# A change to a kernel

A Trainium2 kernel in raw Bass. Each change is traced through the code before it is run; then its result is given, and at the end why.

## The inputs

From the reference program:

~~~python
kernel_name = 'mk_gnn_preln_d4_gnn_r16_60fa2c'
~~~

The reference program's inputs, by name, type and shape:

~~~text
x: float32 [6250, 16]
src: int32 [206250]
dst: int32 [206250]
edge_attr_16: float32 [206250, 16]
edge_attr_8: float32 [206250, 8]
edge_type_90: int32 [206250]
L0_gnn_W1: float32 [16, 32]
L0_gnn_b1: float32 [32]
L0_gnn_W2: float32 [32, 16]
L0_gnn_b2: float32 [16]
L1_gnn_W_msg: float32 [16, 256]
L1_gnn_b_msg: float32 [256]
L1_gnn_W_attn: float32 [16, 256]
L1_gnn_b_attn: float32 [256]
L2_gnn_Ws: float32 [16, 16]
L2_gnn_Wa: float32 [1, 48]
L2_gnn_weight: float32 [30, 16, 16]
L2_gnn_w_comp: float32 [90, 30]
L3_gnn_root_w: float32 [16, 16]
L3_gnn_root_b: float32 [16]
L3_gnn_edge_w: float32 [8, 256]
L3_gnn_edge_b: float32 [256]
~~~

## The kernel

This version passes the check below. Parts that the changes do not touch are left out, as marked.

~~~python
import concourse.bass as bass
from concourse import mybir
from contextlib import ExitStack
N, E, F = 6250, 206250, 16
P = 125
C = E // P
J = N // P
R = 90
NB = 30
D8 = 8
BL = 50
NBL = C // BL
HALF = (NBL - 1) // 2
B1 = 10
NB1 = C // B1
THIRD = NB1 // 3
GROUPS = (3, 3, 3, 1)
SUB = 33
SUBW = C // SUB
MAXES = 2 * B1 - 1
CH = F * F
ROW = 3 * CH
AR = 35200
KX = 6 * F + 3
TW = F + 1
K9 = D8 + 1
PW = F * K9
BIG = 1e38
FAR = 1.0e6
EPS = 1e-5
NARROW = ("conv1", "conv2", "rel", "nn")
WIDTH = {"conv1": F, "conv2": F, "rel": 2 * F, "nn": F}
GROW = {"conv1": F, "conv2": F, "rel": TW, "nn": PW}
PICKED = NARROW
ROOTS = ("deg", "ln1", "ln2", "ln3", "ln4")
PARTS = 3
LANES = 8
NG = (J + LANES - 1) // LANES
Q4 = 4
CHUNKS = {"conv1": (3, 3), "conv2": (4, 3), "rel": (3, 3), "nn": (3, 3)}
NQ = {L: sum(c) for L, c in CHUNKS.items()}
XP = {L: Q4 * n for L, n in NQ.items()}
NP = {L: BL - n for L, n in XP.items()}
TRI = 3
NTRI = XP["nn"] // TRI
NPAIR = XP["rel"] // 2
HC = XP["rel"] // 2
PUTS = {"conv1": 1, "conv2": 1, "rel": 2, "nn": 0}
QW = Q4 * P
def graph_layers(nc, A, out):
    f32, i32, bf16, fp16 = mybir.dt.float32, mybir.dt.int32, mybir.dt.bfloat16, mybir.dt.float16
    ALU, ACT, AX = mybir.AluOpType, mybir.ActivationFunctionType, mybir.AxisListType
    X = AX.X
    ctx = ExitStack()
    with ctx:
        def sb(name, shape, dt=f32):
            return ctx.enter_context(nc.sbuf_tensor(name, shape, dt))
        def dram(name, shape, dt=f32):
            return nc.dram_tensor(name, shape, dt).ap()
        sems = {}
        def S(name):
            if name not in sems:
                sems[name] = ctx.enter_context(nc.semaphore(name))
            return sems[name]
        def pooled(L):
            return NP[L]
        def total(L, key):
            nq = NQ[L]
            codes = 48 if L == "rel" else 32
            return {"g0": 16 * pooled(L) * (HALF + 1), "g1": 16 * pooled(L) * HALF,
                    "r0": 16 * (HALF + 1), "r1": 16 * HALF, "run": NBL, "hg": 16, "hs": 16,
                    "ns": 16 * J, "merged": 1, "tt": 1, "cs": 1, "cb": 1,
                    "code0": codes * (HALF + 1), "code1": codes * HALF, "tb": 1,
                    "oh": 2 * NBL, "acc": nq * NBL, "mk": nq * NBL,
                    "sum": nq * NBL, "put": PUTS[L] * NBL}[key]
        def upto(L, key, value):
            return value + sum(total(M, key) for M in NARROW[:NARROW.index(L)])
# ... lines 78 to 99 left out
        ident = sb("ident", [128, 128])
# ... lines 101 to 114 left out
        TB = sb("TB", [P, PARTS, J * F], bf16)
# ... lines 116 to 124 left out
        arena = sb("arena", [128, AR])
        def ar(a, n):
            return arena[0:P, a:a + n]
        SR = ar(22400, 2 * BL * 2 * F)
        EA = ar(25600, 2 * BL * F)
        def one_hots(L, ats):
            return [ar(at, NG * q * QW // 2).bitcast(bf16).rearrange("p (g c) -> p g c", g=NG)
                    for at, q in zip(ats, CHUNKS[L])]
        def codes(L, ats):
            return [arena[:, at:at + XP[L] * P // 2].bitcast(fp16) for at in ats]
        def masks(at):
            return arena[:, at:at + 3 * QW].rearrange("p (s c) -> p s c", s=3)
        GC = ar(0, 2 * BL * F).rearrange("p (s t w) -> p s t w", s=2, t=BL)
        GR = ar(0, 2 * NP["rel"] * TW).rearrange("p (s t w) -> p s t w", s=2, t=NP["rel"])
        HW = ar(900, BL * TW).rearrange("p (t w) -> p t w", t=BL)
        HS = ar(1760, 2 * XP["rel"] * TW).rearrange("p (s t w) -> p s t w", s=2, t=XP["rel"])
        TR2 = ar(4940, HC * CH)
        OT = [arena[0:R, at:at + HC * P // 2].bitcast(bf16) for at in (8012, 8762)]
        TI = [arena[:, at:at + XP["rel"] * P // 2].bitcast(fp16) for at in (30100, 31600)]
        GN = ar(0, 2 * NP["nn"] * PW).rearrange("p (s t w) -> p s t w", s=2, t=NP["nn"])
        GB = {"conv1": GC, "conv2": GC, "rel": GR, "nn": GN}
# ... lines 146 to 149 left out
        V = ar(2580, BL * TW)
        MR = V[:, 0:BL * F].rearrange("p (t c) -> p t c", t=BL)
        SC2 = V[:, BL * F:BL * TW]
        TM = ar(8988, XP["nn"] * PW)
        MN = ar(12444, BL * F).rearrange("p (t c) -> p t c", t=BL)
        E9 = ar(13244, 2 * BL * K9).rearrange("p (s t k) -> p s t k", s=2, k=K9)
        OH = {"conv1": one_hots("conv1", (7250, 16000)), "conv2": one_hots("conv2", (7250, 16000)),
              "rel": one_hots("rel", (9520, 14770)), "nn": one_hots("nn", (14144, 27200))}
        PI = {"conv1": codes("conv1", (27200, 28950)), "conv2": codes("conv2", (27200, 28950)),
              "rel": codes("rel", (20020, 25600)), "nn": codes("nn", (19394, 20894))}
        LI = {"conv1": codes("conv1", (30700, 32450)), "conv2": codes("conv2", (30700, 32450)),
              "rel": codes("rel", (27100, 28600)), "nn": codes("nn", (24000, 32450))}
        MK = {"conv1": masks(1600), "conv2": masks(1600), "rel": masks(3440), "nn": masks(7488)}
        o = 0
        XS = ar(o, 3 * B1 * ROW).rearrange("p (s a t c) -> p s a t c", s=3, a=3, t=B1); o += 3 * B1 * ROW
        GH = ar(o, 3 * B1 * F).rearrange("p (s t f) -> p s t f", s=3, t=B1); o += 3 * B1 * F
        XT = arena[0:KX, o:o + 3 * B1 * P // 2].bitcast(bf16).rearrange("p (s c) -> p s c", s=3); o += 3 * B1 * P // 2
        W6 = arena[0:KX, o:o + CH].bitcast(bf16); o += CH
        KR = ar(o, 3 * 2 * B1).rearrange("p (s t k) -> p s t k", s=3, k=2); o += 6 * B1
        neg = ar(o, P); o += P
        DC = ar(o, CH); o += CH
        SC = ar(o, 2 * CH).rearrange("p (a c) -> p a c", a=2); o += 2 * CH
        CT = arena[:, o:o + 6 * P].rearrange("p (a c) -> p a c", a=6); o += 6 * P
        YT = arena[:, o:o + 6 * 126].rearrange("p (a c) -> p a c", a=6); o += 6 * 126
        FT = arena[:, o:o + 4 * P].rearrange("p (a c) -> p a c", a=4); o += 4 * P
        CB = ar(o, ROW); o += ROW
        HG = ar(o, ROW); o += ROW
        HM = ar(o, 3 * CH).rearrange("p (a c) -> p a c", a=3); o += 3 * CH
        W1F = arena[0:F + 1, o:o + 2 * CH]; o += 2 * CH
        W1R = arena[0:F + 1, o:o + 2 * CH]; o += 2 * CH
        W1B = arena[0:F + 1, o:o + 3 * CH].bitcast(bf16).rearrange("p (a c) -> p a c", a=3); o += 3 * CH
        assert o <= AR, o
        NODE = ar(0, 2 * 5 * ROW).rearrange("p (s j c) -> p s j c", s=2, j=5)
        o = 0
        dsti = ar(o, C).bitcast(i32); o += C
        prevd = ar(o, C).bitcast(i32); o += C
        typi = ar(o, C).bitcast(i32); o += C
        wide = ar(o, J * P); o += J * P
# ... lines 188 to 196 left out
        CQ = 15
# ... lines 198 to 200 left out
        TR = arena[0:P, 0:4 * R * TW].rearrange("p (s c) -> p s c", s=4)
        TP = arena[0:P, 0:J * (PW + F)].rearrange("p (j c) -> p j c", j=J)
        HT32 = arena[0:2 * F, 0:J * P]
        XN = ar(8000, J * 48).bitcast(bf16).rearrange("p (j k) -> p j k", k=6 * F)
        NT6 = arena[0:6 * F, 10500:10500 + J * P // 2].bitcast(bf16)
        WR6 = arena[0:6 * F, 13700:13700 + R * TW // 2].bitcast(bf16)
        WRB = arena[0:F, 14500:14500 + 3 * R * TW // 2].bitcast(bf16).rearrange("p (a c) -> p a c", a=3)
        NS = ar(20000, J * 2 * F)
        nodeT = arena[0:F, 22000:22000 + J * P]
        PS = ctx.enter_context(nc.psum_tensor("PS", [128, 4096], f32))
# ... lines 211 to 227 left out
        def nodes(t):
            return t.rearrange("(p j) f -> p (j f)", p=P)
        def edges(t):
            return t.rearrange("(p c) -> p c", p=P)
        def edges_w(t):
            return t.rearrange("(p c) f -> p (c f)", p=P)
        def flat(t):
            return t.rearrange("p j f -> p (j f)")
        ea16 = edges_w(A["edge_attr_16"])
        ea8 = edges_w(A["edge_attr_8"])
        def blocks(step, half, fori):
            step(0, 0, 0, True)
            step(1, 1, 0, True)
            with fori(1, half) as k:
                step(2 * k, 0, k, False)
                step(2 * k + 1, 1, k, False)
            step(2 * half, 0, half, False)
        def lagged(step, half, fori):
            step(0, 0, 0, True, None)
            step(1, 1, 0, True, (0, 0, 0, True))
            step(2, 0, 1, False, (1, 1, 0, True))
            with fori(1, half - 1) as k:
                step(2 * k + 1, 1, k, False, (2 * k, 0, k, False))
                step(2 * k + 2, 0, k + 1, False, (2 * k + 1, 1, k, False))
            step(2 * half - 1, 1, half - 1, False, (2 * half - 2, 0, half - 1, False))
            step(2 * half, 0, half, False, (2 * half - 1, 1, half - 1, False))
        def wide_dma(eng, to, of, sem):
            for a, b in ((0, 112), (112, P)):
                eng.dma_start(to[a:b], of[a:b]).then_inc(S(sem), 16)
        def triples(step, fori):
            for s in range(3):
                step(s, s, 0, True)
            with fori(1, THIRD) as k:
                for s in range(3):
                    step(3 * k + s, s, k, False)
        block = ctx.enter_context(nc.Block())
        @block.sync
        def _(sp):
# ... lines 266 to 350 left out
            for n, part in enumerate((0, 1, 2, 0, 1, 0)):
                sp.dma_start(W6[n * F:(n + 1) * F, :], W1B[0:F, part, :]).then_inc(S("l_w6"), 16)
            for part in range(3):
                sp.dma_start(W6[6 * F + part:6 * F + part + 1, :], W1B[F:F + 1, part, :]).then_inc(S("l_w6"), 16)
            sp.wait_ge(S("wrel"), 1)
            sp.dma_start(d_w.rearrange("a r o -> r a o"), small[0:R, 640:896].rearrange("r (a o) -> r a o", a=F))\
# ... lines 357 to 365 left out
            sp.wait_ge(S("x6_1"), 16 * (5 * HALF + 2))
            def features(b, s):
                sp.dma_start(XT[:, s, :], d_x6[:, bass.ds(b * (B1 * P), B1 * P)]).then_inc(S(f"soft_x{s}"), 16)
            def flags(b, s):
                sp.dma_start(KR[:, s], edges_w(d_kr)[:, bass.ds(b * (2 * B1), 2 * B1)].rearrange("p (t k) -> p t k", k=2))\
                    .then_inc(S(f"soft_k{s}"), 16)
            def put(b, s, a, t, n):
                wide_dma(sp, edges_w(d_soft[a])[:, bass.ds(b * (B1 * CH) + t * CH, n * CH)],
                         XS[:, s, a, t:t + n, :].rearrange("p t c -> p (t c)"), f"soft_s{s}")
            def store(b, s, done):
                sp.wait_ge(S("soft_sum"), (B1 - 1) * b + B1 // 2)
                put(b, s, 1, 0, B1 // 2)
                put(b, s, 2, 0, B1 // 2)
                put(b, s, 0, 0, B1)
                sp.wait_ge(S("soft_done"), done)
                put(b, s, 1, B1 // 2, B1 // 2)
                put(b, s, 2, B1 // 2, B1 // 2)
            def soft(b, s, k, first, last=False):
                if not last:
                    if not first or s == 2:
                        sp.wait_ge(S("soft_mm"), 4 * (b - 1))
                    features(b + 1, (s + 1) % 3)
                if not first:
                    sp.wait_ge(S("soft_done"), b - 2)
                flags(b, s)
                if not first or s == 2:
                    store(b - 2, (s + 1) % 3, b - 1)
            features(0, 0)
            for s in range(3):
                soft(s, s, 0, True)
            with sp.Fori(1, THIRD - 1) as k:
                for s in range(3):
                    soft(3 * k + s, s, k, False)
            for s in range(3):
                soft(NB1 - 3 + s, s, THIRD - 1, False, s == 2)
            store(NB1 - 2, 1, NB1 - 1)
            store(NB1 - 1, 2, NB1)
            sp.wait_ge(S("wk_parts"), 3)
            for n, part in enumerate((0, 1, 2, 0, 1, 0)):
                sp.dma_start(WR6[n * F:(n + 1) * F, :], WRB[:, part, :]).then_inc(S("l_w6"), 16)
            for j in range(J):
# ... lines 407 to 421 left out
        def _(gp):
            gp.memset(prevd[0:1, 0:1], -1)
            gp.memset(head_pos[:, :], 0).then_inc(S("pw"), 1)
            gp.iota(qi[:, :], pattern=[[1, J]], base=0, channel_multiplier=J).then_inc(S("iota"), 1)
            gp.memset(ident[:, :], 0.0).then_inc(S("id"), 1)
            gp.wait_ge(S("id"), 1)
            gp.affine_select(out=ident[:, :], in_=ident[:, :], compare_op=ALU.not_equal, fill=1.0,
# ... lines 429 to 431 left out
            def gather(dst, table, index, sem):
                gp.indirect_dma_start(out=dst, out_offset=None, in_=table,
                                      in_offset=bass.IndirectOffsetOnAxis(ap=index, axis=0)).then_inc(S(sem), 16)
            def scatter(table, index, src, sem):
                gp.indirect_dma_start(out=table, out_offset=bass.IndirectOffsetOnAxis(ap=index, axis=0), in_=src,
                                      in_offset=None, bounds_check=table.shape[0] - 1, oob_is_err=False).then_inc(S(sem), 16)
            gp.wait_ge(S("q1"), 1)
            gp.wait_ge(S("d_sub"), 16)
# ... lines 440 to 471 left out
            gp.wait_ge(S("tab_conv2"), 16)
            narrow("conv2")
            gp.wait_ge(S("tab_soft"), 16)
            for b in range(NB1):
                s = b % 3
                if b >= 3:
                    gp.wait_ge(S("soft_prod"), 4 * (b - 2))
                for t in range(B1):
                    gather(GH[:, s, t, :], d_feat, srci[:, b * B1 + t:b * B1 + t + 1], f"soft_g{s}")
            for s in range(3):
                gp.wait_ge(S(f"soft_s{s}"), 160 * THIRD)
            for a in range(3):
                gather(HG[:, a * CH:(a + 1) * CH], d_soft[a], head_pos[:, :], "soft_hg")
# ... lines 485 to 501 left out
        def _(act):
            def store_runs(L):
                w = WIDTH[L]
                run = edges_w(d_run[L])
                return lambda b, s: act.dma_start(run[:, bass.ds(b * (BL * w), BL * w)],
                                                  SR[:, s * BL * w:(s + 1) * BL * w]).then_inc(S(f"n_r{s}"), 16)
            act.wait_ge(S("l_dst"), 32)
            act.dma_start(first_dst[:, :], edges(A["dst"])[:, 0:1], allow_slow_non_contiguous=True).then_inc(S("l_fd"), 16)
            def root(name):
                act.wait_ge(S("root_var"), ROOTS.index(name) + 1)
                act.activation(st2[:, :], st1[:, :], ACT.Sqrt).then_inc(S("root_std"), 1)
# ... lines 513 to 520 left out
            def put(L, b, s):
                act.wait_ge(S("n_sum"), upto(L, "sum", NQ[L] * (b + 1)))
                act.activation(GC[:, s, NP[L]:BL, :], PS[0:P, 3584:3584 + XP[L] * F].rearrange("p (t f) -> p t f", f=F),
                               ACT.Copy).then_inc(S("n_put"), 1)
            def pooled_rows(b, s, k, first):
                act.wait_ge(S(f"n_g{s}"), upto("rel", f"g{s}", 16 * NP["rel"] * (k + 1)))
                if not (first and s == 0):
                    act.wait_ge(S("n_run"), upto("rel", "run", b))
                act.activation(HW[:, 0:NP["rel"], :], GR[:, s], ACT.Copy).then_inc(S("n_gc"), 1)
            def put_half(b, s, first, c):
                act.wait_ge(S("n_sum"), upto("rel", "sum", NQ["rel"] * b + CHUNKS["rel"][0] * (c + 1)))
                if not first:
                    act.wait_ge(S("n_run"), upto("rel", "run", b - 1))
                act.activation(HS[:, s, c * HC:(c + 1) * HC, :],
                               PS[0:P, 3584 + c * HC * TW:3584 + (c + 1) * HC * TW].rearrange("p (t f) -> p t f", f=TW),
                               ACT.Copy).then_inc(S("n_put"), 1)
            def edge_rows(b, s, k, first):
                act.wait_ge(S(f"ea_{s}"), 16 * (HALF + 1 - s) + 16 * (k + 1))
                if not first:
                    act.wait_ge(S("n_run"), upto("nn", "run", b - 1))
                act.activation(E9[:, s, :, 0:D8], EA[:, s * BL * D8:(s + 1) * BL * D8].rearrange("p (t k) -> p t k", k=D8),
                               ACT.Copy).then_inc(S("n_e9"), 1)
            def x6_out(b, s, k, first, g):
                i = 5 * s + g
                act.wait_ge(S("x6_tr"), 5 * b + g + 1)
                if not first or i >= 2:
                    act.wait_ge(S(f"x6_{i % 2}"), 80 * k + 16 * (i // 2))
                bank = PS[0:KX, (i % 2) * 1024:(i % 2) * 1024 + B1 * 64].bitcast(bf16)\
                    .rearrange("p (t c) -> p t c", t=B1)
                act.activation(X6T[:, i % 2, :].rearrange("p (t c) -> p t c", t=B1), bank[:, :, 0:P],
                               ACT.Copy).then_inc(S("x6_ev"), 1)
                act.wait_ge(S("x6_ev"), 5 * b + g + 1)
                act.dma_start(d_x6[:, bass.ds(b * (BL * P) + g * (B1 * P), B1 * P)], X6T[:, i % 2, :])\
                    .then_inc(S(f"x6_{i % 2}"), 16)
            def picked(L):
                store = store_runs(L)
                x6 = L == "conv1"
                def step(b, s, k, first, last):
                    if last and x6:
                        x6_out(*last, 0)
                    if L == "rel" and last:
                        pooled_rows(*last)
                        put_half(last[0], last[1], last[3], 1)
                    if L == "rel":
                        put_half(b, s, first, 0)
                    elif L == "nn":
                        edge_rows(b, s, k, first)
                    elif last:
                        if not last[3]:
                            act.wait_ge(S("n_run"), upto(L, "run", b - 2))
                        put(L, last[0], last[1])
                    if last and x6:
                        for g in (1, 2, 3, 4):
                            x6_out(*last, g)
                    if last:
                        act.wait_ge(S("n_run"), upto(L, "run", last[0] + 1))
                        store(last[0], last[1])
                if L == "nn":
                    act.wait_ge(S("n_tb"), upto(L, "tb", 1))
                lagged(step, HALF, act.Fori)
                if L == "rel":
                    pooled_rows(NBL - 1, 0, HALF, False)
                    put_half(NBL - 1, 0, False, 1)
                elif L != "nn":
                    act.wait_ge(S("n_run"), upto(L, "run", NBL - 2))
                    put(L, NBL - 1, 0)
                if x6:
                    for g in range(5):
                        x6_out(NBL - 1, 0, HALF, False, g)
                act.wait_ge(S("n_run"), upto(L, "run", NBL))
                store(NBL - 1, 0)
# ... lines 592 to 594 left out
            for n in range((J + 3) // 4):
                act.wait_ge(S("t1"), n + 1)
                w = min(4, J - 4 * n) * P
                act.activation(nodeT[:, n * 500:n * 500 + w], PS[0:F, (n % 2) * 512:(n % 2) * 512 + w],
                               ACT.Copy).then_inc(S("t1_ev"), 1)
            act.wait_ge(S("l_w"), 16 * 10)
            for n in range((J + 3) // 4):
                act.wait_ge(S("hid"), n + 1)
                w = min(4, J - 4 * n) * P
                act.activation(HT32[:, n * 500:n * 500 + w], PS[0:2 * F, 1024 + (n % 2) * 512:1024 + (n % 2) * 512 + w],
                               ACT.Relu, bias=b1c[:, 0:1]).then_inc(S("hid_ev"), 1)
            picked("conv2")
            root("ln2")
            def soft(b, s, k, first):
                for n in range(6):
                    act.wait_ge(S("soft_diff"), 6 * b + n + 1)
                    bank = PS[0:P, (6 + n % 2) * 512:(7 + n % 2) * 512]
                    if n < 5:
                        t = B1 - 2 - 2 * n
                        act.activation(XS[:, s, 1, t:t + 2, :], bank.rearrange("p (t c) -> p t c", t=2), ACT.Exp)\
                           .then_inc(S("soft_exp"), 1)
                    else:
                        act.activation(DC, bank[:, 0:CH], ACT.Exp, bias=KR[:, s, 0, 0:1]).then_inc(S("soft_exp"), 1)
            act.wait_ge(S("h_soft"), 1)
            triples(soft, act.Fori)
            act.wait_ge(S("cd"), 2)
            act.activation(FT[:, :, :], FT[:, :, :], ACT.Exp).then_inc(S("ce"), 1)
            act.wait_ge(S("hd"), 1)
            act.activation(HM[:, 0:2, :], HM[:, 0:2, :], ACT.Exp).then_inc(S("he"), 1)
            root("ln3")
            for n in range((J + 7) // 8):
# ... lines 626 to 628 left out
                act.activation(NT6[:, 8 * n * P:(8 * n + w) * P].rearrange("p (j c) -> p j c", c=P), bank[:, 0:w, 0:P],
                               ACT.Copy).then_inc(S("t2_ev"), 1)
            for j in range(J):
                for n in range(2):
# ... lines 633 to 640 left out
            for n in range((J + 3) // 4):
                act.wait_ge(S("t3"), n + 1)
                w = min(4, J - 4 * n) * P
                act.activation(nodeT[:, n * 500:n * 500 + w], PS[0:F, (n % 2) * 512:(n % 2) * 512 + w],
                               ACT.Copy).then_inc(S("t3_ev"), 1)
            for n in range((J + 2) // 3):
                act.wait_ge(S("nn_mm"), n + 1)
# ... lines 648 to 652 left out
            act.wait_ge(S("nn_ev"), (J + 2) // 3)
            act.activation(tmp2[:, :, :], TP[:, :, PW:PW + F], ACT.Copy).then_inc(S("nn_rows"), 1)
            picked("nn")
        @block.tensor
        def _(pe):
# ... lines 658 to 660 left out
            pe.wait_ge(S("bnd"), 1)
            pe.matmul(PS[0:P, 0:P], ones[0:1, 0:P], small[0:1, 400:400 + P], start=True, stop=True).then_inc(S("bnd_b"), 1)
            pe.wait_ge(S("code"), 1)
            for n, t in enumerate((pval, lval, tval)):
# ... lines 665 to 673 left out
            pe.matmul(PS[0:F, 512:515], small[0:F, 0:F], small[0:F, 16:19], start=True, stop=True)
            pe.matmul(PS[0:P, 1024:1024 + F], carryT[0:F, 0:P], small[0:F, 0:F], start=True, stop=True).then_inc(S("gate_v"), 1)
            pe.wait_ge(S("wa"), 2)
            pe.matmul(PS[0:P, 1536:1536 + F], carryT[0:F, 0:P], small[0:F, 0:F], start=True, stop=True)
            pe.matmul(PS[:, 3584:3585], foldt[:, :], small[0:F, 20:21], start=True, stop=True).then_inc(S("gate_v"), 1)
            pe.transpose(PS[0:NB, 2048:2048 + R], small[0:R, 32:32 + NB], ident[0:R, 0:R]).then_inc(S("wct"), 1)
            pe.wait_ge(S("wct_c"), 1)
            pe.matmul(PS[0:R, 2560:2560 + F * F], small[0:NB, 480:480 + R], small[0:NB, 64:64 + F * F],
                      start=True, stop=True).then_inc(S("wrel_p"), 1)
            pe.wait_ge(S("diag"), 1)
            pe.matmul(PS[:, 3072:3072 + P], ones[0:P, :], diag[:, :], start=True, stop=True).then_inc(S("run_p"), 1)
            pe.wait_ge(S("setup"), 1)
            def carries(L, slot):
                w = WIDTH[L]
                pe.wait_ge(S("n_run"), upto(L, "run", NBL))
                tail = SR[:, slot * BL * w:(slot + 1) * BL * w].rearrange("p (t f) -> p t f", f=w)[:, BL - 1, :]
                pe.transpose(PS[0:w, 3072:3072 + P], tail, ident[0:P, 0:P]).then_inc(S("n_tt"), 1)
                pe.wait_ge(S("n_cs"), upto(L, "cs", 1))
                pe.transpose(PS[0:P, 3584:3584 + w], carryT[0:w, 0:P], ident[0:w, 0:w]).then_inc(S("n_cb"), 1)
            def node_transposes(sem, ready):
                pe.wait_ge(S(ready), 1)
                for n in range((J + 3) // 4):
                    if n >= 2:
                        pe.wait_ge(S(sem + "_ev"), n - 1)
                    for j in range(4 * n, min(4 * n + 4, J)):
                        ins = pe.transpose(PS[0:F, (n % 2) * 512 + (j % 4) * P:(n % 2) * 512 + (j % 4 + 1) * P],
                                           h[:, j, :], ident[0:P, 0:P])
                    ins.then_inc(S(sem), 1)
            def split_tr(b, s, k, first, g):
                i = 5 * s + g
                if g == 0:
                    pe.wait_ge(S("split"), b + 1)
                if not first or i >= 2:
                    pe.wait_ge(S("x6_ev"), 5 * b + g - 1)
                bank = PS[0:KX, (i % 2) * 1024:(i % 2) * 1024 + B1 * 64].bitcast(bf16)\
                    .rearrange("p (t c) -> p t c", t=B1)
                for t in range(B1):
                    ins = pe.transpose(bank[:, t, 0:P], X6[:, g * B1 + t, 0:KX], identb[0:P, 0:P])
                ins.then_inc(S("x6_tr"), 1)
# ... lines 713 to 760 left out
            def picked(L):
                pe.wait_ge(S("n_tb"), upto(L, "tb", 1))
                nq = NQ[L]
                def step(b, s, k, first, last):
                    for q in range(nq):
                        pick(L, b, q, not last)
                        if q >= 2:
                            sum_lanes(L, b, q - 2, not last)
                        elif last:
                            sum_lanes(L, last[0], nq - 2 + q, last[0] == 0 if isinstance(last[0], int) else False)
                        if L == "conv1" and last and q < 5:
                            split_tr(*last, q)
                        if L == "rel" and q >= 4:
                            type_weights(b, q - 4, not last)
                        elif L == "rel" and last:
                            type_weights(last[0], q + 2, last[3] and last[1] == 0)
                lagged(step, HALF, pe.Fori)
                for q in (nq - 2, nq - 1):
                    sum_lanes(L, NBL - 1, q, False)
                if L == "rel":
                    for j in (2, 3, 4, 5):
                        type_weights(NBL - 1, j, False)
# ... lines 783 to 788 left out
            for n in range((J + 3) // 4):
# ... lines 790 to 793 left out
                pe.matmul(PS[0:2 * F, 1024 + (n % 2) * 512:1024 + (n % 2) * 512 + w], w1[:, :],
                          nodeT[:, n * 500:n * 500 + w], start=True, stop=True).then_inc(S("hid"), 1)
            pe.wait_ge(S("hid_ev"), (J + 3) // 4)
            for j in range(J):
                at = 2048 + (j // 32) * 512 + (j % 32) * F
                ins = pe.matmul(PS[0:P, at:at + F], HT32[:, j * P:(j + 1) * P], w2[:, :], start=True, stop=True)
            ins.then_inc(S("conv2_in"), 1)
            picked("conv2")
            carries("conv2", 0)
            pe.wait_ge(S("l_w6"), 16 * 9)
            pe.wait_ge(S("neg"), 1)
            def products(b, s, k, which):
                if 0 in which:
                    pe.wait_ge(S(f"soft_x{s}"), 16 * (k + 1))
                for g in which:
                    if not isinstance(b, int) or 4 * b + g >= 2:
                        pe.wait_ge(S("soft_prod"), 4 * b + g - 1)
                    for n in range(GROUPS[g]):
                        bank, t = 3 * (g % 2) + n, 3 * g + n
                        ins = pe.matmul(PS[0:P, bank * 512:(bank + 1) * 512], XT[:, s, t * P:(t + 1) * P],
                                        W6[:, :], start=True, stop=True)
                    ins.then_inc(S("soft_mm"), 1)
            def soft(b, s, k, first, last=False):
                if not last:
                    products(b + 1, (s + 1) % 3, k + (s == 2), (0, 1))
                for n in range(6):
                    if n >= 4 and not last:
                        products(b + 1, (s + 1) % 3, k + (s == 2), (n - 2,))
                    pe.wait_ge(S("soft_max"), MAXES * b + min(B1 + 1 + 2 * n, MAXES))
                    if not first or 6 * s + n >= 2:
                        pe.wait_ge(S("soft_exp"), 6 * b + n - 1)
                    bank = PS[0:P, (6 + n % 2) * 512:(7 + n % 2) * 512]
                    if n < 5:
                        t = B1 - 2 - 2 * n
                        pe.matmul(bank, ident[0:P, 0:P], XS[:, s, 1, t:t + 2, :], start=True, stop=False)
                        pe.matmul(bank, neg, XS[:, s, 0, t:t + 2, :], start=False, stop=True).then_inc(S("soft_diff"), 1)
                    else:
                        pe.matmul(bank[:, 0:CH], ident[0:P, 0:P], XS[:, (s + 2) % 3, 0, B1 - 1, :], start=True, stop=False)
                        pe.matmul(bank[:, 0:CH], neg, XS[:, s, 0, 0, :], start=False, stop=True).then_inc(S("soft_diff"), 1)
            products(0, 0, 0, (0, 1, 2, 3))
            for s in range(3):
                soft(s, s, 0, True)
            with pe.Fori(1, THIRD - 1) as k:
                for s in range(3):
                    soft(3 * k + s, s, k, False)
            for s in range(3):
                soft(NB1 - 3 + s, s, THIRD - 1, False, s == 2)
            pe.wait_ge(S("soft_done"), NB1)
            for a in range(6):
                ins = pe.transpose(PS[:, (a // 4) * 512 + (a % 4) * 128:(a // 4) * 512 + (a % 4) * 128 + P],
                                   XS[:, 2, a // 2, B1 - 1, (a % 2) * 128:(a % 2 + 1) * 128], ident[0:P, 0:P])
            ins.then_inc(S("ct"), 1)
            pe.wait_ge(S("cc"), 4)
# ... lines 847 to 859 left out
            for j in range(J):
                for n in range(3):
# ... lines 862 to 867 left out
                    pe.matmul(PS[0:P, bank:bank + 510], NT6[:, j * P:(j + 1) * P], WR6[:, n * 510:(n + 1) * 510],
                              start=True, stop=True).then_inc(S("rel_mm"), 1)
            pe.wait_ge(S("rel_act"), 2 * J)
            pe.wait_ge(S("rel_evd"), J)
# ... lines 872 to 887 left out
        def _(dve):
            v = nc.vector
            count = [0]
            def link(ins):
                count[0] += 1
                ins.then_inc(S("dve"), 1)
                dve.wait_ge(S("dve"), count[0])
            def bc(ap, n):
                return ap.unsqueeze(2).broadcast_to([ap.shape[0], ap.shape[1], n])
            def mid(ap, n):
                return ap.unsqueeze(1).broadcast_to([ap.shape[0], n, ap.shape[1]])
# ... lines 899 to 1026 left out
                def own_link(i):
                    n[0] += 1
                    i.then_inc(own, 1)
                    dve.wait_ge(own, 8 * b + n[0])
# ... lines 1031 to 1046 left out
                def one_hot(b, s, k, i, lo, hi):
                    if lo == 0 and i == 0:
                        dve.wait_ge(S(f"n_code{s}"), upto(L, f"code{s}", (48 if L == "rel" else 32) * (k + 1)))
                    if lo == 0 and (not isinstance(b, int) or b > 0):
                        dve.wait_ge(S("n_acc"), upto(L, "acc", nq * (b - 1) + sum(CHUNKS[L][:i + 1])))
                    at, n = sum(CHUNKS[L][:i]) * QW, CHUNKS[L][i] * QW
                    for c in range(lo, hi):
                        ins = v.tensor_scalar(OH[L][i][:, c, :], PI[L][s][0:P, at:at + n], lane[0:P, c:c + 1], None, ALU.is_equal)
                    if hi == NG:
                        ins.then_inc(S("n_oh"), 1)
                def mask(b, s, q, start):
                    dve.wait_ge(S("n_acc"), upto(L, "acc", nq * b + q + 1))
                    if q >= 3:
                        dve.wait_ge(S("n_sum"), upto(L, "sum", nq * b + q - 2))
                    elif not start:
                        dve.wait_ge(S("n_sum"), upto(L, "sum", nq * (b - 1) + nq - 2 + (q - nq) % 3))
                    v.scalar_tensor_tensor(MK[L][:, q % 3, :], LI[L][s][:, q * QW:(q + 1) * QW], lane[:, NG:NG + 1],
                                           PS[:, 2048 + (q % 3) * 512:2048 + (q % 3) * 512 + QW],
                                           ALU.is_equal, ALU.mult).then_inc(S("n_mk"), 1)
# ... lines 1066 to 1086 left out
                def product(b, s, u):
                    if u == 0:
                        dve.wait_ge(S("n_e9"), b + 1)
                    dve.wait_ge(S("n_sum"), upto(L, "sum", nq * b + (TRI * u + TRI - 1) // Q4 + 1))
                    at = (u % 4) * 512
                    v.tensor_tensor(TM[:, u * TRI * PW:(u + 1) * TRI * PW].rearrange("p (t o k) -> p t o k", t=TRI, k=K9),
                                    PS[0:P, at:at + TRI * PW].rearrange("p (t o k) -> p t o k", t=TRI, k=K9),
                                    E9[:, s, NP[L] + u * TRI:NP[L] + (u + 1) * TRI, :].unsqueeze(2).broadcast_to([P, TRI, F, K9]),
                                    ALU.mult).then_inc(S("n_pr"), 1)
                def messages(b, s, k):
                    n, own = NP[L], S("n_dve")
                    dve.wait_ge(S("n_pr"), NPAIR * NBL + NTRI * (b + 1))
                    v.tensor_reduce(MN[:, n:BL, :], TM.rearrange("p (t o k) -> p t o k", o=F, k=K9), X, ALU.add)
                    dve.wait_ge(S(f"n_g{s}"), upto(L, f"g{s}", 16 * n * (k + 1)))
                    rows = GN[:, s].rearrange("p t (o k) -> p t o k", k=K9)
                    v.tensor_tensor(rows, rows, E9[:, s, 0:n, :].unsqueeze(2).broadcast_to([P, n, F, K9]),
                                    ALU.mult).then_inc(own, 1)
                    dve.wait_ge(own, 12 * NBL + 2 * b + 1)
                    v.tensor_reduce(MN[:, 0:n, :], rows, X, ALU.add).then_inc(own, 1)
                    dve.wait_ge(own, 12 * NBL + 2 * b + 2)
                def type_hot(b, s, c):
                    if c or not isinstance(b, int) or b > 0:
                        dve.wait_ge(S("n_w"), NPAIR * (b - 1) + NPAIR // 2 * (c + 1)) if not isinstance(b, int) or b > 0 else None
                    v.tensor_scalar(OT[c][:, :], TI[s][0:R, c * HC * P:(c + 1) * HC * P], lane[0:R, 0:1], None, ALU.is_equal)\
                        .then_inc(S("n_ot"), 1)
# ... lines 1112 to 1125 left out
                def fold_inputs(b, c):
                    dve.wait_ge(S("n_pr"), NPAIR * b + NPAIR // 2 * (c + 1))
                    at = NP["rel"] + c * HC
                    v.tensor_reduce(HW[:, at:at + HC, 0:F], TR2.rearrange("p (t o i) -> p t o i", o=F, i=F), X, ALU.add)\
                        .then_inc(S("n_dve"), 1)
                def gate(b, s):
                    n, own = NP["rel"], S("n_dve")
                    dve.wait_ge(S("n_gc"), b + 1)
                    v.tensor_tensor(SC2[:, 0:n], HW[:, 0:n, F], gate_e[:, bass.ds(b * BL, n)], ALU.add)
                    v.tensor_tensor(SC2[:, n:BL], HS[:, s, :, F], gate_e[:, bass.ds(b * BL + n, BL - n)], ALU.add).then_inc(own, 1)
                    dve.wait_ge(own, 8 * NBL + 4 * b + 3)
                    v.tensor_tensor(MR, HW[:, :, 0:F], bc(SC2, F), ALU.mult).then_inc(own, 1)
                    dve.wait_ge(own, 8 * NBL + 4 * b + 4)
# ... lines 1139 to 1261 left out
            for n in range(3):
                v.tensor_copy(W1B[:, n, :], W1F).then_inc(S("w1_parts"), 1)
                dve.wait_ge(S("w1_parts"), n + 1)
                if n < 2:
                    link(v.tensor_tensor(W1F, W1F, W1B[:, n, :], ALU.subtract))
            v.tensor_scalar(neg, ident[0:P, 0:P], -1.0, None, ALU.mult).then_inc(S("neg"), 1)
            link(v.memset(XS[:, 2, 0, B1 - 1, :], -BIG))
            link(v.memset(XS[:, 2, 1:3, B1 - 1, :], 0.0))
            def maxima(b, s):
                for n in range(MAXES):
                    if n == 0:
                        dve.wait_ge(S("soft_prod"), 4 * b + 4)
                    else:
                        dve.wait_ge(S("soft_max"), MAXES * b + n)
                    if n < B1:
                        prev = XS[:, s, 0, n - 1, :] if n else XS[:, (s + 2) % 3, 0, B1 - 1, :]
                        v.scalar_tensor_tensor(XS[:, s, 0, n, :], prev, KR[:, s, n, 0:1], XS[:, s, 1, n, :],
                                               ALU.add, ALU.max).then_inc(S("soft_max"), 1)
                    else:
                        t = MAXES - 1 - n
                        v.scalar_tensor_tensor(XS[:, s, 0, t, :], XS[:, s, 0, t + 1, :], KR[:, s, t + 1, 0:1],
                                               XS[:, s, 0, t, :], ALU.add, ALU.max).then_inc(S("soft_max"), 1)
                    yield
            def sums(b, s):
                def weigh(t):
                    dve.wait_ge(S("soft_exp"), 6 * b + (B1 - t) // 2)
                    v.tensor_tensor(XS[:, s, 2, t:t + 2, :], XS[:, s, 2, t:t + 2, :],
                                    XS[:, s, 1, t:t + 2, :], ALU.mult).then_inc(S("soft_num"), 1)
                weigh(B1 - 2)
                yield
                weigh(0)
                yield
                dve.wait_ge(S("soft_exp"), 6 * b + 6)
                dve.wait_ge(S("soft_done"), b) if not isinstance(b, int) or b > 0 else None
                v.tensor_tensor(SC, XS[:, (s + 2) % 3, 1:3, B1 - 1, :], mid(DC, 2),
                                ALU.mult).then_inc(S("soft_carry"), 1)
                yield
                for t in range(B1):
                    to = XS[:, s, 1:3, t, :]
                    if t == 0:
                        dve.wait_ge(S("soft_num"), 5 * b + 2)
                        dve.wait_ge(S("soft_carry"), b + 1)
                        ins = v.tensor_tensor(to, to, SC, ALU.add)
                    else:
                        if t % 2 == 0:
                            dve.wait_ge(S("soft_num"), 5 * b + min(t // 2 + 2, 5))
                        dve.wait_ge(S("soft_sum"), (B1 - 1) * b + t)
                        ins = v.scalar_tensor_tensor(to, XS[:, s, 1:3, t - 1, :], KR[:, s, t, 1:2], to, ALU.mult, ALU.add)
                    ins.then_inc(S("soft_sum") if t < B1 - 1 else S("soft_done"), 1)
                    yield
                    if t % 2 and t < B1 - 3:
                        weigh(t + 1)
                        yield
            def soft(b, s, k, first):
                dve.wait_ge(S(f"soft_g{s}"), 16 * B1 * (k + 1))
                dve.wait_ge(S(f"soft_k{s}"), 16 * (k + 1))
                if not first:
                    dve.wait_ge(S(f"soft_s{s}"), 160 * k)
                t = 0
                for g, n in enumerate(GROUPS):
                    dve.wait_ge(S("soft_mm"), 4 * b + g + 1)
                    at = 3 * (g % 2) * 512
                    for a in range(2):
                        ins = v.tensor_tensor(XS[:, s, 1 + a, t:t + n, :].rearrange("p t (i o) -> p t i o", i=F),
                                              PS[0:P, at:at + n * 512].rearrange("p (t a i o) -> p t a i o", a=2, i=F, o=F)[:, :, a],
                                              GH[:, s, t:t + n, :].unsqueeze(3).broadcast_to([P, n, F, F]), ALU.mult)
                    ins.then_inc(S("soft_prod"), 1)
                    t += n
                other = iter(()) if first and s == 0 else sums(b - 1, (s + 2) % 3)
                for _ in maxima(b, s):
                    next(other, None)
                for _ in other:
                    pass
# ... lines 1335 to 1412 left out
_OUTS = [((N, F), 'float32')]
def kernel(**inputs):
# ... lines 1415 to 1420 left out
    for name in sorted(inputs):
        a = _np.ascontiguousarray(inputs[name])
        arrays[f"in_{name}"] = a
        args[name] = nc.dram_tensor(f"in_{name}", a.shape, _mybir.dt.from_np(a.dtype), kind="ExternalInput").ap()
    out = nc.dram_tensor("out_0", _OUTS[0][0], _mybir.dt.float32, kind="ExternalOutput").ap()
# ... lines 1426 to 1429 left out
~~~

## The check

Each version is built for the chip and then run in the instruction-level simulator with its race detector on. The run must end, and the outputs must be finite and agree with the reference within bounds. A version can fail by a data race, a semaphore race, a deadlock, NaN or inf, wrong values, a read of memory that it has not written, or a refusal by the build. The simulator fills memory that was never written with NaN and refuses most reads of bytes that still belong to an earlier tile. The race detector takes semaphore waits and drains, with what follows from them, as order. Queue order serves between TensorE's matmuls and transposes, except in the row-tile case below; on another engine it does not order a compute instruction's write after an earlier compute instruction's read, whatever the distance. It also counts as data races, when nothing orders them, two engines on one PSUM bank and 32-partition quadrant, reads included; two matmuls from different row tiles of one tiling mode into one bank and quadrant; and two Pool instructions in which different Q7 cores both read or both write the same 16 partitions, the cores being counted from each operand's start partition. A wait on an engine's compute instruction covers its earlier compute instructions. Most reads of SBUF or PSUM bytes last written under another tensor's name are refused, padding included.

## Change 1, to the kernel above

~~~diff
--- before.py
+++ after.py
@@ -14,7 +14,10 @@
 B1 = 10
 NB1 = C // B1
 THIRD = NB1 // 3
-GROUPS = (3, 3, 3, 1)
+GROUPS = (2, 2, 2)
+NG3 = len(GROUPS)
+AT = sum(GROUPS)
+NA = B1 - AT
 SUB = 33
 SUBW = C // SUB
 MAXES = 2 * B1 - 1
@@ -169,6 +172,8 @@
         neg = ar(o, P); o += P
         DC = ar(o, CH); o += CH
         SC = ar(o, 2 * CH).rearrange("p (a c) -> p a c", a=2); o += 2 * CH
+        PB_END = o + 3 * NA * 2 * CH
+        PB = ar(o, 3 * NA * 2 * CH).rearrange("p (s t a c) -> p s t a c", s=3, t=NA, a=2)
         CT = arena[:, o:o + 6 * P].rearrange("p (a c) -> p a c", a=6); o += 6 * P
         YT = arena[:, o:o + 6 * 126].rearrange("p (a c) -> p a c", a=6); o += 6 * 126
         FT = arena[:, o:o + 4 * P].rearrange("p (a c) -> p a c", a=4); o += 4 * P
@@ -178,7 +183,8 @@
         W1F = arena[0:F + 1, o:o + 2 * CH]; o += 2 * CH
         W1R = arena[0:F + 1, o:o + 2 * CH]; o += 2 * CH
         W1B = arena[0:F + 1, o:o + 3 * CH].bitcast(bf16).rearrange("p (a c) -> p a c", a=3); o += 3 * CH
-        assert o <= AR, o
+        o = max(o, 32768)
+        assert PB_END <= o <= AR, o
         NODE = ar(0, 2 * 5 * ROW).rearrange("p (s j c) -> p s j c", s=2, j=5)
         o = 0
         dsti = ar(o, C).bitcast(i32); o += C
@@ -382,22 +388,23 @@
                 put(b, s, 2, B1 // 2, B1 // 2)
             def soft(b, s, k, first, last=False):
                 if not last:
-                    if not first or s == 2:
-                        sp.wait_ge(S("soft_mm"), 4 * (b - 1))
-                    features(b + 1, (s + 1) % 3)
+                    if not first or s >= 1:
+                        sp.wait_ge(S("soft_mm"), NG3 * b)
+                    features(b + 2, (s + 2) % 3)
                 if not first:
                     sp.wait_ge(S("soft_done"), b - 2)
                 flags(b, s)
                 if not first or s == 2:
                     store(b - 2, (s + 1) % 3, b - 1)
             features(0, 0)
+            features(1, 1)
             for s in range(3):
                 soft(s, s, 0, True)
             with sp.Fori(1, THIRD - 1) as k:
                 for s in range(3):
                     soft(3 * k + s, s, k, False)
             for s in range(3):
-                soft(NB1 - 3 + s, s, THIRD - 1, False, s == 2)
+                soft(NB1 - 3 + s, s, THIRD - 1, False, s >= 1)
             store(NB1 - 2, 1, NB1 - 1)
             store(NB1 - 1, 2, NB1)
             sp.wait_ge(S("wk_parts"), 3)
@@ -475,7 +482,8 @@
             for b in range(NB1):
                 s = b % 3
                 if b >= 3:
-                    gp.wait_ge(S("soft_prod"), 4 * (b - 2))
+                    gp.wait_ge(S("soft_prod"), NG3 * (b - 2))
+                    gp.wait_ge(S("soft_ap"), NA * (b - 2))
                 for t in range(B1):
                     gather(GH[:, s, t, :], d_feat, srci[:, b * B1 + t:b * B1 + t + 1], f"soft_g{s}")
             for s in range(3):
@@ -605,8 +613,25 @@
                                ACT.Relu, bias=b1c[:, 0:1]).then_inc(S("hid_ev"), 1)
             picked("conv2")
             root("ln2")
-            def soft(b, s, k, first):
+            def scaled(b, s, k, t):
+                n = t - AT
+                act.wait_ge(S("soft_am"), NA * b + n + 1)
+                if n == 0:
+                    act.wait_ge(S(f"soft_g{s}"), 16 * B1 * (k + 1))
+                    if not isinstance(b, int) or b >= 3:
+                        act.wait_ge(S("soft_num"), 5 * (b - 2))
+                bank = PS[0:P, (4 + n % 2) * 512:(5 + n % 2) * 512].rearrange("p (a i o) -> p i a o", a=2, i=F)
+                for i in range(F):
+                    ins = act.activation(PB[:, s, n].rearrange("p a (i o) -> p i a o", i=F)[:, i], bank[:, i], ACT.Copy,
+                                         scale=GH[:, s, t, i:i + 1])
+                ins.then_inc(S("soft_ap"), 1)
+            def soft(b, s, k, first, left):
+                if left >= 1:
+                    for t in range(AT + 1, B1):
+                        scaled(b + 1, (s + 1) % 3, k + (s == 2), t)
                 for n in range(6):
+                    if n == 4 and left >= 2:
+                        scaled(b + 2, (s + 2) % 3, k + (s >= 1), AT)
                     act.wait_ge(S("soft_diff"), 6 * b + n + 1)
                     bank = PS[0:P, (6 + n % 2) * 512:(7 + n % 2) * 512]
                     if n < 5:
@@ -616,7 +641,16 @@
                     else:
                         act.activation(DC, bank[:, 0:CH], ACT.Exp, bias=KR[:, s, 0, 0:1]).then_inc(S("soft_exp"), 1)
             act.wait_ge(S("h_soft"), 1)
-            triples(soft, act.Fori)
+            for t in range(AT, B1):
+                scaled(0, 0, 0, t)
+            scaled(1, 1, 0, AT)
+            for s in range(3):
+                soft(s, s, 0, True, 2)
+            with act.Fori(1, THIRD - 1) as k:
+                for s in range(3):
+                    soft(3 * k + s, s, k, False, 2)
+            for s in range(3):
+                soft(NB1 - 3 + s, s, THIRD - 1, False, 2 - s)
             act.wait_ge(S("cd"), 2)
             act.activation(FT[:, :, :], FT[:, :, :], ACT.Exp).then_inc(S("ce"), 1)
             act.wait_ge(S("hd"), 1)
@@ -802,42 +836,66 @@
             carries("conv2", 0)
             pe.wait_ge(S("l_w6"), 16 * 9)
             pe.wait_ge(S("neg"), 1)
-            def products(b, s, k, which):
-                if 0 in which:
+            def products(b, s, k, g):
+                if g == 0:
                     pe.wait_ge(S(f"soft_x{s}"), 16 * (k + 1))
-                for g in which:
-                    if not isinstance(b, int) or 4 * b + g >= 2:
-                        pe.wait_ge(S("soft_prod"), 4 * b + g - 1)
-                    for n in range(GROUPS[g]):
-                        bank, t = 3 * (g % 2) + n, 3 * g + n
-                        ins = pe.matmul(PS[0:P, bank * 512:(bank + 1) * 512], XT[:, s, t * P:(t + 1) * P],
-                                        W6[:, :], start=True, stop=True)
-                    ins.then_inc(S("soft_mm"), 1)
-            def soft(b, s, k, first, last=False):
-                if not last:
-                    products(b + 1, (s + 1) % 3, k + (s == 2), (0, 1))
+                    if not isinstance(b, int) or b > 0:
+                        pe.wait_ge(S("soft_prod"), NG3 * b)
+                if g == 2:
+                    pe.wait_ge(S("soft_prod"), NG3 * b + 1)
+                for n in range(GROUPS[g]):
+                    bank, t = 2 * (g % 2) + n, 2 * g + n
+                    ins = pe.matmul(PS[0:P, bank * 512:(bank + 1) * 512], XT[:, s, t * P:(t + 1) * P],
+                                    W6[:, :], start=True, stop=True)
+                ins.then_inc(S("soft_mm"), 1)
+            def scalable(b, s, k, t):
+                n = t - AT
+                if n == 0:
+                    pe.wait_ge(S(f"soft_x{s}"), 16 * (k + 1))
+                if not isinstance(b, int) or NA * b + n >= 2:
+                    pe.wait_ge(S("soft_ap"), NA * b + n - 1)
+                pe.matmul(PS[0:P, (4 + n % 2) * 512:(5 + n % 2) * 512], XT[:, s, t * P:(t + 1) * P],
+                          W6[:, :], start=True, stop=True).then_inc(S("soft_am"), 1)
+            def soft(b, s, k, first, left):
+                ahead, k1 = (s + 1) % 3, k + (s == 2)
+                if left >= 1:
+                    products(b + 1, ahead, k1, 0)
+                    products(b + 1, ahead, k1, 1)
+                    for t in range(AT + 2, B1):
+                        scalable(b + 1, ahead, k1, t)
                 for n in range(6):
-                    if n >= 4 and not last:
-                        products(b + 1, (s + 1) % 3, k + (s == 2), (n - 2,))
+                    if n == 4 and left >= 2:
+                        scalable(b + 2, (s + 2) % 3, k + (s >= 1), AT)
+                    if n == 5 and left >= 1:
+                        products(b + 1, ahead, k1, 2)
                     pe.wait_ge(S("soft_max"), MAXES * b + min(B1 + 1 + 2 * n, MAXES))
                     if not first or 6 * s + n >= 2:
                         pe.wait_ge(S("soft_exp"), 6 * b + n - 1)
                     bank = PS[0:P, (6 + n % 2) * 512:(7 + n % 2) * 512]
                     if n < 5:
                         t = B1 - 2 - 2 * n
-                        pe.matmul(bank, ident[0:P, 0:P], XS[:, s, 1, t:t + 2, :], start=True, stop=False)
+                        logits = XS[:, s, 1, t:t + 2, :] if t < AT else PB[:, s, t - AT:t - AT + 2, 0, :]
+                        pe.matmul(bank, ident[0:P, 0:P], logits, start=True, stop=False)
                         pe.matmul(bank, neg, XS[:, s, 0, t:t + 2, :], start=False, stop=True).then_inc(S("soft_diff"), 1)
                     else:
                         pe.matmul(bank[:, 0:CH], ident[0:P, 0:P], XS[:, (s + 2) % 3, 0, B1 - 1, :], start=True, stop=False)
                         pe.matmul(bank[:, 0:CH], neg, XS[:, s, 0, 0, :], start=False, stop=True).then_inc(S("soft_diff"), 1)
-            products(0, 0, 0, (0, 1, 2, 3))
+                if left >= 2:
+                    scalable(b + 2, (s + 2) % 3, k + (s >= 1), AT + 1)
+            products(0, 0, 0, 0)
+            products(0, 0, 0, 1)
+            for t in range(AT, B1):
+                scalable(0, 0, 0, t)
+            products(0, 0, 0, 2)
+            for t in (AT, AT + 1):
+                scalable(1, 1, 0, t)
             for s in range(3):
-                soft(s, s, 0, True)
+                soft(s, s, 0, True, 2)
             with pe.Fori(1, THIRD - 1) as k:
                 for s in range(3):
-                    soft(3 * k + s, s, k, False)
+                    soft(3 * k + s, s, k, False, 2)
             for s in range(3):
-                soft(NB1 - 3 + s, s, THIRD - 1, False, s == 2)
+                soft(NB1 - 3 + s, s, THIRD - 1, False, 2 - s)
             pe.wait_ge(S("soft_done"), NB1)
             for a in range(6):
                 ins = pe.transpose(PS[:, (a // 4) * 512 + (a % 4) * 128:(a // 4) * 512 + (a % 4) * 128 + P],
@@ -1270,12 +1328,15 @@
             def maxima(b, s):
                 for n in range(MAXES):
                     if n == 0:
-                        dve.wait_ge(S("soft_prod"), 4 * b + 4)
+                        dve.wait_ge(S("soft_prod"), NG3 * b + NG3)
                     else:
                         dve.wait_ge(S("soft_max"), MAXES * b + n)
+                    if AT <= n < B1:
+                        dve.wait_ge(S("soft_ap"), NA * b + n - AT + 1)
                     if n < B1:
+                        logits = XS[:, s, 1, n, :] if n < AT else PB[:, s, n - AT, 0, :]
                         prev = XS[:, s, 0, n - 1, :] if n else XS[:, (s + 2) % 3, 0, B1 - 1, :]
-                        v.scalar_tensor_tensor(XS[:, s, 0, n, :], prev, KR[:, s, n, 0:1], XS[:, s, 1, n, :],
+                        v.scalar_tensor_tensor(XS[:, s, 0, n, :], prev, KR[:, s, n, 0:1], logits,
                                                ALU.add, ALU.max).then_inc(S("soft_max"), 1)
                     else:
                         t = MAXES - 1 - n
@@ -1285,7 +1346,8 @@
             def sums(b, s):
                 def weigh(t):
                     dve.wait_ge(S("soft_exp"), 6 * b + (B1 - t) // 2)
-                    v.tensor_tensor(XS[:, s, 2, t:t + 2, :], XS[:, s, 2, t:t + 2, :],
+                    rows = XS[:, s, 2, t:t + 2, :] if t < AT else PB[:, s, t - AT:t - AT + 2, 1, :]
+                    v.tensor_tensor(XS[:, s, 2, t:t + 2, :], rows,
                                     XS[:, s, 1, t:t + 2, :], ALU.mult).then_inc(S("soft_num"), 1)
                 weigh(B1 - 2)
                 yield
@@ -1319,8 +1381,8 @@
                     dve.wait_ge(S(f"soft_s{s}"), 160 * k)
                 t = 0
                 for g, n in enumerate(GROUPS):
-                    dve.wait_ge(S("soft_mm"), 4 * b + g + 1)
-                    at = 3 * (g % 2) * 512
+                    dve.wait_ge(S("soft_mm"), NG3 * b + g + 1)
+                    at = 2 * (g % 2) * 512
                     for a in range(2):
                         ins = v.tensor_tensor(XS[:, s, 1 + a, t:t + n, :].rearrange("p t (i o) -> p t i o", i=F),
                                               PS[0:P, at:at + n * 512].rearrange("p (t a i o) -> p t a i o", a=2, i=F, o=F)[:, :, a],
~~~

### Trace

1. Hunks in order.
 - Constants: GROUPS becomes (2,2,2), NG3=3, AT=6, NA=4.
 - Arena: PB, three slots of 4 rows × 2 × 256 words, laid over CT onward; the assert changes.
 - sync: XT is prefetched two blocks ahead, and the wait becomes `NG3 * b`.
 - Pool: gathers wait on `soft_prod` and the new `soft_ap`.
 - ScalarE: `scaled` reads banks 4 and 5 and writes PB; new `left` argument.
 - TensorE: `products` uses banks 0 to 3; `scalable` uses banks 4 and 5 and raises `soft_am`; diff logits for t≥6 come from PB.
 - VectorE: `maxima` and `weigh` read PB for rows 6 to 9; counts become NG3; product banks start at `2 * (g % 2) * 512`.

2. Space. XS 23040, GH 23520, XT 25395, W6 25651, KR 25711, neg 25836, DC 26092, SC 26604. PB adds 3·4·512=6144, so PB_END=32748. The old chain runs CT 27372, YT 28128, FT 28628, CB 29396, HG 30164, HM 30932, W1F 31444, W1R 31956, W1B 32724, then max gives 32768. `assert PB_END <= o <= AR` holds, and the arena's size is unchanged.

3. Does PB destroy something still needed? W1B is the source of the W6 DMAs. TensorE waits `S("l_w6"), 16 * 9` and `neg` before any `scalable`, and ScalarE writes PB only after `soft_am`. The `neg` increment follows all the W1F and W1B work on VectorE, and a wait covers earlier instructions of that engine. conv2's code tables (LI at 30700 and 32450) are read by VectorE masks before `neg` too. HG is gathered after `soft_s` reaches 160·55, which needs `soft_done` 165, behind every PB read. CT is fed by transposes made after `soft_done` 165. Whether YT, CB or HM get a value before the loop lies in left-out lines; the printed uses all come after it.

4. XT overwrite. sync's soft(1) waits `soft_mm` ≥ 3, then loads block 3 into slot 0. Block 0's readers are products 0, 1, scalable t=6..9, then products 2, in that queue order; the third `soft_mm` comes last. A middle trip b=30 waits 90 and writes the slot of block 29. Block 29's scalable 6 and 7 are in TensorE soft(27), 8 and 9 at the start of soft(28), and products(29, 2) at n=5 of soft(28). TensorE matmuls complete in program order, as the Trainium skill states for MATMULs, so 90 covers all of them. Last loads: loop b=161 loads 163, tail b=162 loads 164, and 163 and 164 load nothing because of `s >= 1`. No block is missed or doubled.
 Slot 2's first load has no wait, but neither slot 2's bytes (24770..25395) nor conv2's SR (22400..24000) meet, and the printed earlier waits of sync still precede it.

5. Which k is waited for? For b+2, `k + (s >= 1)`: s=0 gives slot 2 at k, s=1 gives slot 0 at k+1, s=2 gives slot 1 at k+1. Both `soft_x` and `soft_g` match. Each slot's next DMA is issued only after its previous readers have signalled, so increments of two uses cannot mix.

6. Sequence of `soft_am`. TensorE: (0,6..9), (1,6), (1,7), then in soft(b): (b+1,8), (b+1,9), (b+2,6), (b+2,7). ScalarE: (0,6..9), (1,6), then (b+1,7..9), (b+2,6). Both run through index 4b+n in order, so `NA * b + n + 1` names the right matmul. Bank reuse waits `soft_ap` ≥ 4b+n−1, which is the read two places earlier in the same bank. The increment is on the last of 16 activations, and ScalarE is strict FIFO with the wait covering its earlier ones.

7. Product banks. Group 0 of b waits `soft_prod` 3b, freeing 0..3; group 1 is covered by it; group 2 waits 3b+1 before rewriting banks 0 and 1. Diffs keep 6 and 7. Banks 4 and 5 last held conv2's sums and masks, read before `neg`. No engine pair shares a bank unordered.

8. PB reuse: can scaled(b,6) overwrite block b−3 early? It waits `soft_num` ≥ 5(b−2). weigh runs for t=8, 0, 2, 4, 6, five per block, so all weighing of b−3 is done. Its maxima are earlier in VectorE's queue. TensorE's logit reads were awaited by ScalarE through `soft_diff` in soft(b−3). Rows 7 to 9 follow on ScalarE. Block 3: the wait is 5, met in VectorE soft(1).

9. PB read after write. maxima n=6..9 waits `soft_ap` 4b+1..4b+4. Diff n=0 waits `soft_max` 19b+11, beyond the maxima that needed 4b+4. weigh(8) waits `soft_exp`, further downstream. All covered.

10. XS rows 6..9 in planes 1 and 2 are now first written by exp and weigh. Could they hit the DMA store of b−3? VectorE waits `soft_s` 160k at the start of soft(b), before the maxima that lead to diff and exp; weigh(b) runs in soft(b+1). The carry memset in slot 2 row 9 is read by sums(0) in soft(1), before block 2's exp. Ordered.

11. Cycles. Start: scalable(0,8) needs `soft_ap` 1, which needs `soft_g0`; Pool's first three blocks have no wait. products(0, 2) needs the first VectorE product, which needs flags(0), issued by sync without a block. scalable(1,6) and (1,7) need 3 and 4, given by scaled(0,8) and (0,9).
 Middle trip b: products(b+1,0) needs VectorE's three products of b, hence products(b,2) from soft(b−1). scalable(b+1,9) needs `soft_ap` 4b+6, scaled(b+1,7), whose matmul ended soft(b−1). At n=4, scalable(b+2,6) needs 4b+7, scaled(b+1,8), at ScalarE's start of soft(b). ScalarE's n=4 then waits `soft_num` 5b, made in VectorE soft(b) from sums(b−1), which needs exps of b−1 and PB of b. products(b+1,2) at n=5 needs VectorE's first product of b+1; VectorE soft(b) needs no exp of b, so it arrives. That product also needs store(b−2), issued in sync soft(b), behind `soft_mm` 3b and `soft_done` b−1, both earlier. GH for b+2 waits prod 3b and ap 4b, both available. Every edge points backwards.
 Tail: left is 2, 1, 0. On TensorE b=162 gives (164,6) and (164,7), b=163 gives the rest; on ScalarE b=162 gives (164,6), b=163 gives the rest.

12. Gather reuse: Pool waits 3(b−2) and 4(b−2), covering both readers of GH for block b−3.

13. Operands. Input `bank[:, i]` and output are [125,2,16] with unit inner step, fp32; the scale is a [125,1] SBUF pointer, which an ACTIVATE takes. ScalarE may read PSUM. The product GH[i]·PS[a,i,o] equals VectorE's. Whether the builder limits Copy with a pointer scale is not stated; the Trainium skill gives scale as immediate or per-partition pointer without excepting Copy. PB diff reads are 2 × 256 columns, one bank.

14. Weighing. The riskiest access is scaled's write to PB slot b%3, closed by `act.wait_ge(S("soft_num"), 5 * (b - 2))`; next is PB over CT onward, closed by `l_w6` with `neg` before and `soft_done` after. No fault follows from the printed lines; the remaining risk is an unseen early write under PB. The forecast is a pass.

Verdict before the run: it passes the check (chance of passing: 84 in 100).

### Result

The version passed the check. It also gave the right result on a Trainium2 chip.

## Why change 1 passed

A near version failed with a data race:

~~~text
RaceCondition: Single-core race (core 0)
WRITE(arena) without proper synchronization with prior op READ(arena) which is PE instruction #12552, but this WRITE is only synchronized with PE instructions through #12551. The current op is SDMA packets on HWDGE queue of SP (qSPDynamicHW) engines 0,1,2,3,4,5,6,7,8,9,10 (#235 on engine 0).
Prior Instruction I-22552 :  PE Matmult wait:S[soft_x0]>=16 out=[dt.float32@PS_set+2048:[[4096, 125], [1, 512]]] in=[dt.bfloat16@arena_set+50790:[[70400, 99], [1, 512]], dt.bfloat16@arena_set+47790:[[70400, 99], [1, 125]]] start_tensor_calc=True stop_tensor_calc=True tile_size=(128, 128) tile_position=(0, 0)  update:S[soft_am]++1
[cut]
~~~

From that version to this one:

~~~diff
--- before.py
+++ after.py
@@ -883,8 +883,9 @@
                 if left >= 2:
                     scalable(b + 2, (s + 2) % 3, k + (s >= 1), AT + 1)
-            for g in range(NG3):
-                products(0, 0, 0, g)
+            products(0, 0, 0, 0)
+            products(0, 0, 0, 1)
             for t in range(AT, B1):
                 scalable(0, 0, 0, t)
+            products(0, 0, 0, 2)
             for t in (AT, AT + 1):
                 scalable(1, 1, 0, t)
~~~

The easiest place to break was the reuse of `XT`. Sync's `soft(1)` waits `soft_mm` ≥ `NG3 * b` = 3 and then loads block 3 into slot 0. The matmuls of `scalable` also read that slot, but they raise `soft_am`, which sync never waits on. They are covered only if they stand before the third `soft_mm` increment in TensorE's queue. `products(0, 0, 0, 2)` placed after the loop `scalable(0, 0, 0, t)` gives that order. In the steady state `products(b + 1, ahead, k1, 2)` at n=5 follows all four `scalable` calls of its block.

The near version issued all three groups first. The message fits: `PS_set+2048` is bank 4, and bf16 offset 47790 is word 23895 = 23520 + 6·125/2, row 6 of slot 0, so PE #12552 is `scalable(0, 0, 0, 6)`. Sync was ordered only through #12551, the last matmul of group 2. The writer is on SP's queue over 11 engines, a divisor of KX = 99; its address is not printed, so `features(3, 0)` is likely.

The rule, that a wait on an engine's compute instruction covers its earlier compute instructions and no later ones, comes from the check's terms and the message. The Trainium skill adds that MATMULs start and complete in program order. The near version on a chip: not run.

The trace in hindsight. The forecast was right. Step 4 decided it: it lists block 0's readers as "products 0, 1, scalable t=6..9, then products 2" and notes that the third `soft_mm` comes last, which is exactly what the near version lacks. Step 2 is false: "CT 27372" should be 26604 + 6·125 = 27354, and every later sum through "W1B 32724" is 18 too high (W1B ends at 32706). `max(o, 32768)` leaves its conclusion intact. Step 7 misnames what banks 4 and 5 held: the printed `mask` reads picked rows there (`PS[:, 2048 + (q % 3) * 512...]`) and writes its masks to the arena, while conv2's sums are read from bank 7 (`PS[0:P, 3584:...]`). The order it needs, VectorE's mask reads before `neg`, still stands. Step 3 rested partly on left-out lines for early writes under PB, and step 13 left open a pointer scale on Copy; the pass and the correct chip result settle both for this kernel.

To carry over. When a buffer gains readers that raise a different semaphore from the one its refilling DMA waits on, check in the prologue as well as the loop that each new reader is either issued before the increment that meets that wait, on the same engine and one whose completion order is stated, or is itself waited for before the refill, directly (as Pool's gathers wait on `soft_ap`) or through another engine's wait.
